# A change to a kernel

A Trainium2 kernel in Tile for eight cores. Each change is traced through the code before it is run; then its result is given, and at the end why.

## The reference

~~~python
import numpy as np
import jax
import jax.numpy as jnp
def _softmax(x, axis=-1):
    return jax.nn.softmax(x, axis=axis)
def _gelu(x):
    return jax.nn.gelu(x, approximate=True)
def _silu(x):
    return jax.nn.silu(x)
def _sigmoid(x):
    return jax.nn.sigmoid(x)
def _layernorm(x, axis=-1, eps=1e-05):
    m = jnp.mean(x, axis=axis, keepdims=True)
    v = jnp.var(x, axis=axis, keepdims=True)
    return (x - m) / jnp.sqrt(v + eps)
def _scatter_add(tgt, idx, src, axis=0):
    return tgt.at[idx].add(src)
def _segment_sum(src, seg, n):
    return jax.ops.segment_sum(src, seg, n)
kernel_name = 'mk_conv_preact_d1_conv_nchw64_r2_faa51e'
def setup_float32(seed: int=0):
    np.random.seed(seed)
    _w = jnp.asarray
    def _rec_inputs():
        import jax
        import jax.numpy as jnp
        _gk = jax.random.key(0)
        x = 7.22e-05 + 1 * jax.random.normal(jax.random.fold_in(_gk, 1), (32, 32, 32, 32), jnp.float32)
        return x
    x = _rec_inputs()
    def _L0_conv_setup():
        import jax, jax.numpy as jnp
        import numpy as np
        PS = 8
        E = 8
        def patchify(x, ps):
            B, C, h, w = x.shape
            nv, nh = (h // ps, w // ps)
            xp = jnp.pad(x, ((0, 0), (0, 0), (1, 1), (1, 1)))
            k = ps + 2
            iv = jnp.arange(nv)[:, None] * ps + jnp.arange(k)[None, :]
            ih = jnp.arange(nh)[:, None] * ps + jnp.arange(k)[None, :]
            win = xp[:, :, iv[:, None, :, None], ih[None, :, None, :]]
            return win.reshape(B * nv * nh, C, k, k)
        def unpatchify(y, h, w, ps):
            y = y[:, :, 1:-1, 1:-1]
            nv, nh = (h // ps, w // ps)
            C = y.shape[1]
            p = y.reshape(-1, C, nv * nh, ps * ps)
            B = p.shape[0]
            p = p.transpose(0, 1, 3, 2)
            p = p.reshape(B, C, ps, ps, nv, nh)
            p = p.transpose(0, 1, 4, 2, 5, 3)
            return p.reshape(B, C, h, w)
        key = jax.random.key(0)
        k1, k2, k3 = jax.random.split(key, 3)
        C = 32
        x = jax.random.normal(k1, (32, C, 32, 32), dtype=jnp.float32)
        Wg = jax.random.normal(k2, (C, E), dtype=jnp.float32) * 0.05
        bg = jnp.zeros((E,), dtype=jnp.float32)
        Wexp = jax.random.normal(k3, (E, C, C, 3, 3), dtype=jnp.float32) * 0.05
        bexp = jnp.zeros((E, C), dtype=jnp.float32)
        return {'x': x, 'Wg': Wg, 'bg': bg, 'Wexp': Wexp, 'bexp': bexp}
    _L0_conv_all = _L0_conv_setup()
    _L0_conv_in = {k: v for k, v in _L0_conv_all.items() if k in ('Wg', 'bg', 'Wexp', 'bexp')}
    del _L0_conv_all
    return {'x': x, 'L0_conv_Wg': _L0_conv_in['Wg'], 'L0_conv_bg': _L0_conv_in['bg'], 'L0_conv_Wexp': _L0_conv_in['Wexp'], 'L0_conv_bexp': _L0_conv_in['bexp']}
def reference_float32(x, L0_conv_Wg, L0_conv_bg, L0_conv_Wexp, L0_conv_bexp):
    import jax
    import jax.numpy as jnp
    def _L0_conv_ref(x, Wg, bg, Wexp, bexp):
        import jax, jax.numpy as jnp
        import numpy as np
        PS = 8
        E = 8
        def patchify(x, ps):
            B, C, h, w = x.shape
            nv, nh = (h // ps, w // ps)
            xp = jnp.pad(x, ((0, 0), (0, 0), (1, 1), (1, 1)))
            k = ps + 2
            iv = jnp.arange(nv)[:, None] * ps + jnp.arange(k)[None, :]
            ih = jnp.arange(nh)[:, None] * ps + jnp.arange(k)[None, :]
            win = xp[:, :, iv[:, None, :, None], ih[None, :, None, :]]
            return win.reshape(B * nv * nh, C, k, k)
        def unpatchify(y, h, w, ps):
            y = y[:, :, 1:-1, 1:-1]
            nv, nh = (h // ps, w // ps)
            C = y.shape[1]
            p = y.reshape(-1, C, nv * nh, ps * ps)
            B = p.shape[0]
            p = p.transpose(0, 1, 3, 2)
            p = p.reshape(B, C, ps, ps, nv, nh)
            p = p.transpose(0, 1, 4, 2, 5, 3)
            return p.reshape(B, C, h, w)
        B, C, H, W = x.shape
        v_pad = PS - H % PS
        h_pad = PS - W % PS
        x = jnp.pad(x, ((0, 0), (0, 0), (0, v_pad), (0, h_pad)))
        h, w = (x.shape[2], x.shape[3])
        patched = patchify(x, PS)
        feat = patched.mean(axis=(2, 3))
        logits = feat @ Wg + bg
        probs = jax.nn.softmax(logits, axis=-1)
        routing = jax.nn.one_hot(jnp.argmax(logits, axis=-1), E, dtype=probs.dtype) * probs
        def expert(w_, b_):
            y = jax.lax.conv_general_dilated(patched, w_, (1, 1), 'SAME', dimension_numbers=('NCHW', 'OIHW', 'NCHW'))
            return jax.nn.relu(y + b_[None, :, None, None])
        outs = jax.vmap(expert)(Wexp, bexp)
        combined = jnp.einsum('ne,encij->ncij', routing, outs)
        y = unpatchify(combined, h, w, PS)
        return y[:, :, :H, :W]
    def _gn(v, G=32, eps=1e-05):
        B_, C_, H_, W_ = v.shape
        g = v.reshape(B_, G, C_ // G, H_, W_)
        m = jnp.mean(g, axis=(2, 3, 4), keepdims=True)
        s = jnp.var(g, axis=(2, 3, 4), keepdims=True)
        return ((g - m) / jnp.sqrt(s + eps)).reshape(v.shape)
    def _ln_c(v, eps=1e-06):
        m = jnp.mean(v, axis=1, keepdims=True)
        s = jnp.var(v, axis=1, keepdims=True)
        return (v - m) / jnp.sqrt(s + eps)
    def _ln_t(v, eps=1e-05):
        m = jnp.mean(v, axis=-1, keepdims=True)
        s = jnp.var(v, axis=-1, keepdims=True)
        return (v - m) / jnp.sqrt(s + eps)
    def _to_tokens(v):
        B_, C_, H_, W_ = v.shape
        return v.reshape(B_, C_, H_ * W_).transpose(0, 2, 1)
    def _from_tokens(t, like):
        B_, C_, H_, W_ = like.shape
        return t.transpose(0, 2, 1).reshape(B_, C_, H_, W_)
    x = x + _L0_conv_ref(_gn(x), L0_conv_Wg, L0_conv_bg, L0_conv_Wexp, L0_conv_bexp)
    return x
_drawn_inputs = setup_float32
def setup_float32(seed=0):
    import zlib
    import numpy as np
    out = dict(_drawn_inputs(seed))
    spreads = {'L0_conv_bg': (0.0, 0.1), 'L0_conv_bexp': (0.0, 0.8)}
    factors = {}
    for name, (base, spread) in spreads.items():
        noise = np.random.default_rng([zlib.crc32(name.encode()), seed]).standard_normal(out[name].shape)
        drawn = base * np.exp(spread * noise) if base else spread * noise
        out[name] = jnp.asarray(drawn.astype(out[name].dtype))
    for name, factor in factors.items():
        out[name] = (out[name] * factor).astype(out[name].dtype)
    return out
def setup_inputs():
    return {k: jnp.asarray(v).astype(jnp.bfloat16) for k, v in setup_float32(0).items()}
def reference(**inputs):
    out = reference_float32(**{k: v.astype(jnp.float32) for k, v in inputs.items()})
    return jax.tree.map(lambda v: v.astype(jnp.bfloat16), out)
~~~

## The kernel

This version passes the check below.

~~~python
import numpy as np
import ml_dtypes
import concourse.tile as tile
import concourse.bass as bass
from concourse import mybir
from concourse.libnrt import (
    PhysicalAddress,
    get_dma_mask_from_physical,
    logical_to_physical_core_id,
)
BF = mybir.dt.bfloat16
F32 = mybir.dt.float32
A = mybir.AluOpType
AF = mybir.ActivationFunctionType
AX = mybir.AxisListType
def input_shard_spec():
    return {"x": (("core_a", "core_b", "hbm"), None, None, None)}
CH = (0, 8, 17, 25)
FIN = (((0, 0), (1, 0), (1, 1), (2, 1), (3, 1)), ((3, 0), (0, 0), (1, 0), (1, 1), (2, 1)))
def _consts():
    eye = np.eye(128, dtype=np.float32)
    c8 = np.zeros((128, 8), np.float32)
    ind = np.zeros((128, 8, 5, 5), np.float32)
    seln = np.zeros((128, 2, 100), np.float32)
    dmask = np.zeros((128, 2, 25), np.float32)
    cnt = np.zeros((128, 5, 5), np.float32)
    for p in range(128):
        c8[p, p % 8] = 1.0
        for k in range(8):
            h, w = (128 * k + p) // 32, (128 * k + p) % 32
            for nv in range(5):
                for nh in range(5):
                    if 8 * nv - 1 <= h <= 8 * nv + 8 and 8 * nh - 1 <= w <= 8 * nh + 8:
                        ind[p, k, nv, nh] = 1.0
        b, c0 = p // 32, p % 32
        for n0 in range(25):
            m = 25 * c0 + n0
            dn = m // 32 - (25 * c0) // 32
            dmask[p, dn, n0] = 0.01
            n = m // 32
            q = 0 if n < 8 else 1 if n < 17 else 2
            seln[p, dn, 4 * CH[q] + b * (CH[q + 1] - CH[q]) + n - CH[q]] = 1.0
    cnt[:] = ind.sum(axis=(0, 1))[None]
    tie = np.tile(np.arange(8, 0, -1, dtype=np.float32), (128, 1))
    cf = np.concatenate(
        [seln.reshape(128, 200), cnt.reshape(128, 25), dmask.reshape(128, 50), tie], axis=1
    )
    sel = np.zeros((128, 2, 5, 4, 32), np.float32)
    s12 = np.zeros((128, 2, 4, 64), np.float32)
    for k in range(2):
        for t, (g, s) in enumerate(FIN[k]):
            for p in range(128):
                if g == 3:
                    if p // 32 % 2 != 1:
                        continue
                    m = 384 + p % 32 - 400 * k
                else:
                    m = 32 * (13 * k + 4 * g) + p - 400 * k
                if 200 * s <= m < 200 * s + 200 and m % 5 < 4 and m % 25 < 20:
                    o = 4 * (m // 25 - 8 * s) + m % 25 // 5
                    sel[p, k, t, m % 5, o] = 1.0
                    if g == 3:
                        s12[p, k, m % 5, 32 * (p // 64) + o] = 1.0
    perm = np.zeros((128, 128), np.float32)
    for p in range(128):
        perm[p, 64 * (p // 32 % 2) + 32 * (p // 64) + p % 32] = 1.0
    sel = np.concatenate([sel.reshape(128, 1280), s12.reshape(128, 512)], axis=1)
    cb = np.concatenate([eye, c8, ind.reshape(128, 200), perm], axis=1)
    bf = ml_dtypes.bfloat16
    return cb.astype(bf), cf.astype(np.float32), sel.astype(bf)
def kernel(tc, ins, outs):
    nc = tc.nc
    x, wexp, bexp = ins["x"], ins["L0_conv_Wexp"], ins["L0_conv_bexp"]
    wg, bg = ins["L0_conv_Wg"], ins["L0_conv_bg"]
    out = outs[0]
    cb_np, cf_np, sel_np = _consts()
    cbd = nc.inline_tensor(cb_np, name="cbd")
    seld = nc.inline_tensor(sel_np, name="seld")
    cfd = nc.inline_tensor(cf_np, name="cfd")
    V, S, G, T = nc.vector, nc.scalar, nc.gpsimd, nc.tensor
    ond = nc.inline_tensor(np.ones((1, 10000), ml_dtypes.bfloat16), name="ond")
    D = nc.dram_tensor("win_scratch", [800, 400], BF)
    D2 = nc.dram_tensor("wg_scratch", [3200, 8], BF)
    E = mybir.EngineType
    with (
        tc.sbuf_pool(name="sb", bufs=1) as sb,
        tc.psum_pool(name="pc", bufs=6) as pc,
        tc.psum_pool(name="pf", bufs=2) as pf,
        tc.manual_schedule(engines={E.PE, E.Activation, E.DVE, E.Pool, E.SP}),
    ):
        def bank():
            return pc.tile([128, 512], F32, name="ps")
        xt = sb.tile([128, 1024], BF, name="xt")
        cb = sb.tile([128, 464], BF, name="cb")
        cf = sb.tile([128, 283], F32, name="cf")
        wt = sb.tile([128, 576], BF, name="wt")
        wr = sb.tile([128, 2, 3, 97], BF, name="wr")
        wgs = sb.tile([128, 25, 8], BF, name="wgs")
        bgr = sb.tile([100, 8], BF, name="bgr")
        xwt = sb.tile([128, 5, 5, 104], BF, name="xw")
        xw = xwt[:, :, :, 0:100].rearrange("p v h (r c) -> p v h r c", r=10)
        selt = sb.tile([128, 1792], BF, name="sel")
        s12 = selt[:, 1280:1792].rearrange("p (k h m) -> p k h m", k=2, h=4)
        sel = selt[:, 0:1280].rearrange("p (k t h m) -> p k t h m", k=2, t=5, h=4)
        Y = sb.tile([128, 7, 256], BF, name="Y")
        xr = sb.tile([128, 2, 2, 256], BF, name="xr")
        Z = sb.tile([97, 25, 4, 10, 10], BF, name="Z")
        warm = sb.tile([128, 2], F32, name="warm")
        wv = wexp.rearrange("e co ci kh kw -> (e co ci kh kw)").rearrange(
            "(ec r f) -> r ec f", r=2, f=576
        )
        bv = bexp.rearrange("e co -> (e co)").rearrange("(ec r q) -> r ec q", r=2, q=2)
        wb = sb.tile([128, 2], BF, name="wb")
        xrv = x.rearrange("(h l) (k c) (v i) w -> k l (c v) h (i w)", l=2, k=2, v=4)
        V.memset(warm[:], 0.0)
        eps = sb.tile([128, 1], F32, name="eps")
        V.memset(eps[:], 1e-5)
        S.activation(warm[:, 1:2], warm[:, 0:1], AF.Sqrt)
        for k in range(2):
            nc.sync.dma_start(
                out=xt[:, 512 * k:512 * k + 512],
                in_=x.rearrange("b c h w -> (b c) (h w)")[:, 512 * k:512 * k + 512],
            )
        nc.sync.dma_start(out=cb[:], in_=cbd[:, :])
        nc.sync.dma_start(
            out=D2[:, :].rearrange("(n c) e -> n (c e)", n=100),
            in_=wg[:, :].rearrange("c e -> (c e)").unsqueeze(0).to_broadcast([100, 256]),
        )
        nc.sync.dma_start(out=cf[:], in_=cfd[:, :])
        for r in range(2):
            nc.sync.dma_start(out=wt[64 * r:64 * r + 64, 0:576], in_=wv[r])
        nc.sync.dma_start(out=wgs[:], in_=D2[:, :].rearrange("(p n) e -> p n e", n=25))
        nc.sync.dma_start(out=selt[:], in_=seld[:, :])
        V.memset(xwt[:].rearrange("p v h f -> p (v h f)"), 0.0)
        V.memset(Y[:, 6, :], 0.0)
        nc.gpsimd.dma_start(out=bgr[:], in_=bg[:].unsqueeze(0).to_broadcast([100, 8]))
        nc.gpsimd.dma_start(
            out=Z[96:97].rearrange("p n b r c -> p (n b r c)"), in_=ond[:, :]
        )
        for k in range(2):
            for l in range(2):
                nc.gpsimd.dma_start(out=xr[64 * l:64 * l + 64, k], in_=xrv[k, l])
        nc.gpsimd.dma_start(out=wb[:], in_=bv)
        eye = cb[:, 0:128]
        c8 = cb[:, 128:136]
        perm = cb[:, 336:464]
        ind = cb[:, 136:336].rearrange("p (k n) -> p k n", k=8)
        seln = cf[:, 0:200].rearrange("p (d n) -> p d n", d=2)
        cnt = cf[:, 200:225]
        dmask = cf[:, 225:275].rearrange("p (d n) -> p d n", d=2)
        tie = cf[0:100, 275:283]
        xT = sb.tile([128, 8, 128], BF, name="xT")
        st = sb.tile([128, 2, 6], F32, name="st")
        mv = sb.tile([128, 2], F32, name="mv")
        sd = sb.tile([128, 1], F32, name="sd")
        rs = sb.tile([128, 1], F32, name="rs")
        nmr = sb.tile([128, 1], F32, name="nmr")
        nm = sb.tile([128, 1], F32, name="nm")
        Fc = sb.tile([128, 25], F32, name="Fc")
        xps = []
        for k2 in range(2):
            ps = bank()
            xps.append(ps)
            for k in range(4):
                kk = 4 * k2 + k
                T.matmul(
                    ps[:, 128 * k:128 * k + 128], xt[:, 128 * kk:128 * kk + 128], eye,
                    start=(k == 0), stop=(k == 3), skip_group_check=True,
                )
        for k in range(2):
            V.bn_stats(out=st[:, k, :], in_=xt[:, 512 * k:512 * k + 512])
        V.bn_aggr(out=mv[:], in_=st[:])
        def xt_evac(k2):
            S.activation(
                xT[:, 4 * k2:4 * k2 + 4, :],
                xps[k2][:].rearrange("p (k m) -> p k m", k=4),
                AF.Copy,
            )
        S.activation(sd[:], mv[:, 1:2], AF.Sqrt, bias=eps[:])
        xt_evac(0)
        V.reciprocal(rs[:], sd[:])
        xv = xt[:].rearrange("p (v r h j) -> p v h r j", v=4, r=8, h=4)
        def norm(eng, o_, i_):
            eng.tensor_scalar(
                out=o_, in0=i_, scalar1=mv[:, 0:1], scalar2=rs[:], op0=A.subtract, op1=A.mult
            )
        G_halo = (xw[:, 0:4, 0:3, 1:9, 9], xv[:, :, 1:4, :, 0])
        norm(G, *G_halo)
        norm(V, xw[:, 0, 0:4, 1:9, 1:9], xv[:, 0])
        V.tensor_scalar(
            out=nmr[:], in0=mv[:, 0:1], scalar1=rs[:], scalar2=-1.0, op0=A.mult, op1=A.mult
        )
        for nv in range(1, 3):
            norm(V, xw[:, nv, 0:4, 1:9, 1:9], xv[:, nv])
        xt_evac(1)
        S.activation(xw[:, 3, 0:4, 1:9, 1:9], xv[:, 3], AF.Identity, bias=nmr[:], scale=rs[:])
        norm(V, xw[:, 0:4, 1:5, 1:9, 0], xv[:, :, :, :, 7])
        Fp = bank()
        for k in range(8):
            T.matmul(Fp[:, 0:25], xT[:, k, :], ind[:, k, :], start=(k == 0), stop=(k == 7))
        V.tensor_scalar(out=nm[:], in0=mv[:, 0:1], scalar1=-1.0, scalar2=None, op0=A.mult)
        V.tensor_copy(xw[:, 1:5, :, 0, :], xw[:, 0:4, :, 8, :])
        S.activation(xw[:, 0:3, :, 9, :], xw[:, 1:4, :, 1, :], AF.Copy)
        S.activation(warm[:, 1:2], sd[:], AF.Exp)
        V.scalar_tensor_tensor(
            out=Fc[:], in0=cnt, scalar=nm[:], in1=Fp[:, 0:25], op0=A.mult, op1=A.add
        )
        wps = bank()
        def warmup(n_, w=16):
            for _ in range(n_):
                T.matmul(
                    wps[:, 0:w], eye, xt[:, 0:w], start=True, stop=True,
                    skip_group_check=True,
                )
        fps = {}
        def fbank(k, *ss):
            bk = pf.tile([128, 512], F32, name="fp")
            for s in ss:
                fps[k, s] = bk
        def resid(k, *ss, first=True):
            bk = fps[k, ss[0]]
            o, w = 64 * ss[0], 64 * len(ss)
            T.matmul(
                bk[o:o + w, :], perm[:, o:o + w], xr[:, k].rearrange("p h f -> p (h f)"),
                start=first, stop=False, skip_group_check=True, tile_position=(0, o),
            )
        fbank(0, 0, 1)
        resid(0, 0, 1)
        fbank(1, 0)
        resid(1, 0)
        warmup(36)
        Dw = D[:, :].rearrange("(c n) (b f) -> b c n f", n=25, b=4)
        Dr = D[:, :].rearrange("(n c) f -> c n f", c=32)
        nc.gpsimd.dma_start(
            out=Dw[:, :, 24], in_=xwt[:, 4, 4, 0:100],
        )
        for kw in range(3):
            for qq in range(2):
                G.tensor_copy(
                    wr[:, qq, kw, 0:96].rearrange("p (h c) -> p h c", h=3),
                    wt[:, 288 * qq:288 * qq + 288].rearrange(
                        "p (c h w) -> p w h c", h=3, w=3
                    )[:, kw],
                )
        G.tensor_copy(wr[:, :, 1, 96], wb[:])
        for k, (c0, c1) in enumerate(((0, 11), (11, 32))):
            for b in range(4):
                nc.sync.dma_start(
                    out=Dw[b, c0:c1, 0:24],
                    in_=xwt[32 * b + c0:32 * b + c1, :, :, 0:100].rearrange(
                        "p v h f -> p (v h) f"
                    )[:, 0:24],
                )
        for n0, n1 in ((0, 8), (8, 17), (17, 25)):
            for kh in range(3):
                nc.sync.dma_start(
                    out=Z[32 * kh:32 * kh + 32, n0:n1].rearrange("p n b r c -> p n (b r c)")[
                        :, :, 0:380
                    ],
                    in_=Dr[:, n0:n1, 10 * kh:10 * kh + 380],
                )
        Fm = sb.tile([128, 2, 25], F32, name="Fm")
        V.scalar_tensor_tensor(
            out=Fm[:], in0=Fc[:].unsqueeze(1).to_broadcast([128, 2, 25]), scalar=rs[:],
            in1=dmask, op0=A.mult, op1=A.mult,
        )
        pr1 = sb.tile([128, 2, 8, 25], F32, name="pr1")
        V.tensor_tensor(
            out=pr1[:],
            in0=Fm[:].unsqueeze(2).to_broadcast([128, 2, 8, 25]),
            in1=wgs[:].rearrange("p n e -> p e n").unsqueeze(1).to_broadcast([128, 2, 8, 25]),
            op=A.mult,
        )
        pr2 = sb.tile([128, 2, 8], F32, name="pr2")
        V.tensor_reduce(out=pr2[:], in_=pr1[:], axis=AX.X, op=A.add)
        lgp = bank()
        for d in range(2):
            T.matmul(
                lgp[0:100, 0:8], seln[:, d, :], pr2[:, d, :], start=(d == 0), stop=(d == 1)
            )
        warmup(3, 512)
        warmup(10)
        lgn = sb.tile([100, 8], F32, name="lgn")
        V.scalar_tensor_tensor(
            out=lgn[:], in0=lgp[0:100, 0:8], scalar=-1.0, in1=bgr[:],
            op0=A.mult, op1=A.subtract,
        )
        nmx = sb.tile([100, 1], F32, name="nmx")
        V.tensor_reduce(out=nmx[:], in_=lgn[:], axis=AX.X, op=A.min)
        ex = sb.tile([100, 8], F32, name="ex")
        sm = sb.tile([100, 1], F32, name="sm")
        S.activation(ex[:], lgn[:], AF.Exp, bias=nmx[:], scale=-1.0, accum_out=sm[:])
        eqt = sb.tile([100, 8], F32, name="eqt")
        V.scalar_tensor_tensor(
            out=eqt[:], in0=lgn[:], scalar=nmx[:], in1=tie, op0=A.is_le, op1=A.mult
        )
        m2 = sb.tile([100, 1], F32, name="m2")
        V.tensor_reduce(out=m2[:], in_=eqt[:], axis=AX.X, op=A.max)
        pr = sb.tile([100, 1], F32, name="pr")
        V.reciprocal(pr[:], sm[:])
        ohr = sb.tile([100, 2, 8, 8], BF, name="ohr")
        V.tensor_scalar(
            out=ohr[:],
            in0=eqt[:].unsqueeze(1).unsqueeze(3).to_broadcast([100, 2, 8, 8]),
            scalar1=m2[:], scalar2=None, op0=A.is_equal,
        )
        dg = sb.tile([100, 100], BF, name="dg")
        S.activation(dg[:], eye[0:100, 0:100], AF.Copy, scale=pr[:])
        ohp = bank()
        T.matmul(ohp[:, 0:100], ohr[:].rearrange("p r e c -> p (r e c)"), dg[:])
        warmup(1, 512)
        BD = [sb.tile([128, 8, 4 * (CH[q + 1] - CH[q])], BF, name=f"BD{q}") for q in range(3)]
        WS = [
            sb.tile([97, 3, 4 * (CH[q + 1] - CH[q]), 32], BF, name=f"WS{q}") for q in range(3)
        ]
        def block_diag(q):
            n_ = 4 * (CH[q + 1] - CH[q])
            V.tensor_tensor(
                out=BD[q][:],
                in0=ohp[:, 4 * CH[q]:4 * CH[q] + n_].unsqueeze(1).to_broadcast([128, 8, n_]),
                in1=c8.unsqueeze(2).to_broadcast([128, 8, n_]),
                op=A.mult,
            )
        def wsel(n, b):
            q = 0 if n < 8 else 1 if n < 17 else 2
            return WS[q], b * (CH[q + 1] - CH[q]) + n - CH[q]
        recv = sb.tile([128, 2, 8, 2, 256], BF, name="recv")
        load = [0, 300]
        def evac(cols, dst, src):
            a, v = load[0] + 51 + cols * 0.834, load[1] + 65 + cols * 1.042
            if a <= v:
                S.activation(dst, src, AF.Copy)
                load[0] = a
            else:
                V.tensor_copy(dst, src)
                load[1] = v
        def select(q, kw):
            np_ = 4 * (CH[q + 1] - CH[q])
            rows = 97 if kw == 1 else 96
            w = 8 * np_
            both = 2 * w <= 512
            for qqs in ([(0, 1)] if both else [(0,), (1,)]):
                pss = [bank() for _ in range(2)]
                for i, qq in enumerate(qqs):
                    for r in range(2):
                        T.matmul(
                            pss[r][0:rows, w * i:w * i + w],
                            wr[64 * r:64 * r + 64, qq, kw, 0:rows],
                            BD[q][64 * r:64 * r + 64, :, :],
                            start=True, stop=True, skip_group_check=True,
                            tile_position=(64 * r, 0),
                        )
                for r in range(2):
                    src = pss[r][0:rows, 0:w * len(qqs)].rearrange(
                        "p (s c n) -> p s c n", s=len(qqs), c=8
                    )
                    dst = WS[q][0:rows, kw, :, :].rearrange("p n (c s) -> p s c n", s=4)[
                        :, 2 * r + qqs[0]:2 * r + qqs[0] + len(qqs)
                    ]
                    evac(w * len(qqs), dst, src)
        def conv_pairs(k, g):
            yp = [bank(), bank()]
            for b in range(4):
                for kw in range(3):
                    rows = 97 if kw == 1 else 96
                    for t in range(2):
                        n = 4 * g + 2 * t
                        ws, i = wsel(13 * k + n, b)
                        T.matmul(
                            yp[t][64 * t:64 * t + 64, 128 * b:128 * b + 128],
                            ws[0:rows, kw, i:i + 2, :].rearrange("p n c -> p (n c)"),
                            Z[0:rows, 13 * k + n:13 * k + n + 2, b, 0:8, kw:kw + 8],
                            start=(kw == 0), stop=(kw == 2), skip_group_check=True,
                            tile_position=(0, 64 * t),
                        )
            for q in range(4):
                src = yp[q // 2][32 * q:32 * q + 32, :].rearrange(
                    "p (b n f) -> p n b f", b=4, n=2
                )[:, q % 2]
                dst = Y[32 * q:32 * q + 32, 3 * k + g, :].rearrange("p (b f) -> p b f", b=4)
                relu(S if q < 2 else V, dst, src)
        def relu(eng, dst, src):
            if eng is S:
                S.activation(dst, src, AF.Relu)
            else:
                V.tensor_scalar(out=dst, in0=src, scalar1=0.0, scalar2=None, op0=A.max)
        def conv_lanes(k, g, *engs, hs=(0, 1)):
            nb = 2
            for h in hs:
                eng = engs[h]
                yp = bank()
                for b in range(nb * h, nb * h + nb):
                    for kw in range(3):
                        rows = 97 if kw == 1 else 96
                        for j in range(4):
                            n = 4 * g + j
                            c = 64 * (b - nb * h)
                            T.matmul(
                                yp[32 * j:32 * j + 32, c:c + 64],
                                wsel(13 * k + n, b)[0][0:rows, kw, wsel(13 * k + n, b)[1], :],
                                Z[0:rows, 13 * k + n, b, 0:8, kw:kw + 8],
                                start=(kw == 0), stop=(kw == 2), skip_group_check=True,
                                tile_position=(0, 32 * j),
                            )
                w = 64 * nb
                relu(eng, Y[:, 3 * k + g, w * h:w * h + w], yp[:, 0:w])
        def mm_lanes(la, k, g, b, c):
            for kw in range(3):
                rows = 97 if kw == 1 else 96
                for j in range(4):
                    n = 13 * k + 4 * g + j
                    ws, i = wsel(n, b)
                    T.matmul(
                        la[32 * j:32 * j + 32, c:c + 64],
                        ws[0:rows, kw, i, :],
                        Z[0:rows, n, b, 0:8, kw:kw + 8],
                        start=(kw == 0), stop=(kw == 2), skip_group_check=True,
                        tile_position=(0, 32 * j),
                    )
        def mm_pairs(yp, k, g, b, c):
            for kw in range(3):
                rows = 97 if kw == 1 else 96
                for t in range(2):
                    n = 13 * k + 4 * g + 2 * t
                    ws, i = wsel(n, b)
                    T.matmul(
                        yp[t][64 * t:64 * t + 64, c:c + 128],
                        ws[0:rows, kw, i:i + 2, :].rearrange("p n c -> p (n c)"),
                        Z[0:rows, n:n + 2, b, 0:8, kw:kw + 8],
                        start=(kw == 0), stop=(kw == 2), skip_group_check=True,
                        tile_position=(0, 64 * t),
                    )
        def pair_evac(yp, k, g, b0, b1):
            nb = b1 - b0
            for q in range(4):
                src = yp[q // 2][32 * q:32 * q + 32, 0:128 * nb].rearrange(
                    "p (b n f) -> p n b f", b=nb, n=2
                )[:, q % 2]
                dst = Y[32 * q:32 * q + 32, 3 * k + g, 64 * b0:64 * b1].rearrange(
                    "p (b f) -> p b f", b=nb
                )
                relu(S if q < 2 else V, dst, src)
        def conv_mixed(k, g):
            la, yp = bank(), [bank(), bank()]
            for b in range(2, 4):
                mm_pairs(yp, k, g, b, 128 * (b - 2))
            for b in range(2):
                mm_lanes(la, k, g, b, 64 * b)
            pair_evac(yp, k, g, 2, 4)
            relu(S, Y[:, 3 * k + g, 0:128], la[:, 0:128])
        def conv_half(k, g):
            la, yp = bank(), [bank(), bank()]
            mm_lanes(la, k, g, 2, 0)
            mm_pairs(yp, k, g, 3, 0)
            relu(V, Y[:, 3 * k + g, 128:192], la[:, 0:64])
            pair_evac(yp, k, g, 3, 4)
        def conv12():
            yp = bank()
            for h in range(2):
                for kw in range(3):
                    rows = 97 if kw == 1 else 96
                    for l in range(2):
                        b = 2 * h + l
                        T.matmul(
                            yp[64 * l:64 * l + 64, 64 * h:64 * h + 64],
                            WS[1][0:rows, kw, 9 * b + 3:9 * b + 5, :].rearrange(
                                "p n c -> p (n c)"
                            ),
                            Z[0:rows, 12, b, 0:8, kw:kw + 8],
                            start=(kw == 0), stop=(kw == 2), skip_group_check=True,
                            tile_position=(0, 64 * l),
                        )
            for l in range(2):
                p = 64 * l + 32
                S.activation(
                    Y[p:p + 32, 6, 0:128], yp[p:p + 32, 0:128],
                    AF.Relu,
                )
        def fin(*jobs, hs=None, first=()):
            for nh in range(4):
                c0, c1 = 0, 2
                if hs is not None and nh < 3:
                    c0, c1 = hs, hs + 1
                elif hs == 0:
                    continue
                for k, g, s in jobs:
                    for l in range(1 if g == 3 else 2):
                        o, w = 64 * s + 32 * l, 64 if g == 3 else 32
                        T.matmul(
                            fps[k, s][o:o + w, :].rearrange(
                                "p (b i m j) -> p m b i j", b=2, i=8, m=4
                            )[:, nh, c0:c1],
                            s12[:, k, nh, :] if g == 3 else sel[:, k, FIN[k].index((g, s)), nh, :],
                            Y[:, 6, 0:128]
                            if g == 3
                            else Y[:, 3 * k + g, :].rearrange(
                                "p (h l f) -> p l h f", h=2, l=2
                            )[:, l, c0:c1],
                            start=(k, g, s) in first, stop=True, skip_group_check=True,
                            tile_position=(0, o),
                        )
        PIECES = ((0, 0), (0, 1), (1, 0), (1, 1))
        def ship(k, s):
            load[0] += 478
            S.activation(
                recv[64 * s:64 * s + 64, k, 0].rearrange("p h f -> p (h f)"),
                fps[k, s][64 * s:64 * s + 64, :], AF.Copy,
            )
        with tc.collective(
            replica_groups=[list(range(8))], shared_outs=[recv[:]], sems=4
        ) as cc:
            for q in range(3):
                block_diag(q)
            for kw in range(3):
                select(0, kw)
            select(1, 0)
            select(1, 1)
            conv_lanes(0, 0, S, V)
            conv_lanes(0, 1, S, V)
            select(1, 2)
            fin((0, 0, 0))
            fin((0, 1, 0), (0, 1, 1))
            ship(0, 0)
            select(2, 0)
            conv12()
            conv_lanes(0, 2, S, V)
            select(2, 1)
            select(2, 2)
            fin((0, 3, 1), (1, 3, 0))
            fin((0, 2, 1))
            ship(0, 1)
            conv_mixed(1, 0)
            conv_lanes(1, 1, V, S)
            fin((1, 0, 0))
            fin((1, 1, 0), hs=0)
            fin((1, 1, 0), hs=1)
            ship(1, 0)
            conv_lanes(1, 2, V, V, hs=(0,))
            conv_half(1, 2)
            fbank(1, 1)
            resid(1, 1)
            fin((1, 1, 1))
            fin((1, 2, 1))
            ship(1, 1)
            for arm in tc.SwitchCoreId([E.Pool], n=512):
                r = arm.logical % 8
                base = arm.logical - r
                if r == 0:
                    cc.wait_entry_barrier(synchronizes=[])
                    continue
                tgt = logical_to_physical_core_id(base, arm.node_id_4 & 1, trn_type="TRN2")
                mask = get_dma_mask_from_physical(arm.pa.phys, tgt)
                pa = PhysicalAddress.from_phys(tgt)
                for i, (k, s) in enumerate(PIECES):
                    p = 64 * s
                    cc.remote_dma(
                        recv[p:p + 64, k, r], recv[p:p + 64, k, 0], remote_sem=cc.sems[i],
                        pid=pa.pnc, routing_id=pa.rid, dma_engine_mask=mask,
                    )
            ov = out.rearrange(
                "(r h l) (k p) (v i) w -> k l p v (r h) (i w)", r=8, h=2, l=2, k=2, v=4
            )
            for arm in tc.SwitchCoreId([E.Pool, E.SP], n=512):
                if arm.logical % 8 != 0:
                    continue
                for i, (k, s) in enumerate(PIECES):
                    cc.wait_inc(
                        cc.sems[i], 16 * 3 + 8 * 4,
                        acquire=[recv[64 * s:64 * s + 64, k]],
                    )
                    for l in range(2):
                        p = 64 * s + 32 * l
                        nc.sync.dma_start(
                            out=ov[k, l, 8 * s:8 * s + 8].rearrange(
                                "p v r f -> (p v) r f"
                            ),
                            in_=recv[p:p + 32, k].rearrange("p r h f -> p (r h) f"),
                        )
~~~

## The check

Each version is built for the chip and then run in the instruction-level simulator with its race detector on. The run must end, and the outputs must be finite and agree with the reference within bounds. A version can fail by a data race, a semaphore race, a deadlock, NaN or inf, wrong values, a read of memory that it has not written, or a refusal by the build. The simulator fills memory that was never written with NaN and refuses most reads of bytes that still belong to an earlier tile. Tile gives a tile its slot at its first write; tiles of one tag take their slots in the order in which the code first writes them, while other ready work may be reordered; a deadlock over slots is found when the kernel is built.

## Change 1, to the kernel above

~~~diff
--- before.py
+++ after.py
@@ -531,15 +531,15 @@
             ship(0, 1)
             conv_mixed(1, 0)
             conv_lanes(1, 1, V, S)
+            fbank(1, 1)
             fin((1, 0, 0))
             fin((1, 1, 0), hs=0)
             fin((1, 1, 0), hs=1)
             ship(1, 0)
+            fin((1, 1, 1), first=((1, 1, 1),))
             conv_lanes(1, 2, V, V, hs=(0,))
             conv_half(1, 2)
-            fbank(1, 1)
-            resid(1, 1)
-            fin((1, 1, 1))
+            resid(1, 1, first=False)
             fin((1, 2, 1))
             ship(1, 1)
             for arm in tc.SwitchCoreId([E.Pool], n=512):
~~~

### Trace

1. Hunk by hunk.
 - `fbank(1, 1)` moves up to just after `conv_lanes(1, 1, V, S)`. It touches tag `fp` of pool `pf` (2 slots) and key `fps[1, 1]`.
 - `fin((1, 1, 1), first=((1, 1, 1),))` moves ahead of `conv_lanes(1, 2, ...)` and gains `start=True`. It writes bank `fps[1,1]`, partitions 64–127.
 - `resid(1, 1, first=False)` now follows that `fin` and has `start=False`. `fin((1, 2, 1))` and `ship(1, 1)` stay in place.

2. Slots of tag `fp`. The tiles in order of first write are (0,0/1), (1,0) and (1,1). The third needs the first tile's slot, whose last reader is the ScalarE copy in `ship(0, 1)`. That copy comes earlier in the code than the new first write, which is the moved `fin` after `ship(1, 0)`. Nothing that `ship(0, 1)` needs depends on the third tile, so there is no cycle. `fps[1, 1]` is set before `fin` looks it up.

3. Inputs of the moved `fin`. It reads `Y[:, 4, :]`, since 3·1+1 = 4. Both halves of that are written by `conv_lanes(1, 1, V, S)`, columns 0–127 and 128–255. `FIN[1].index((1, 1))` is 3, so `sel[:, 1, 3, nh, :]` exists. Both sources are written before the read.

4. Which columns and partitions does each matmul write? `hs` is None, so `c0, c1 = 0, 2` for every `nh`. The view `"p (b i m j) -> p m b i j"` with b=2, i=8, m=4 gives j = 8, and `[:, nh, 0:2]` covers 128 of the 512 columns. The four `nh` values take disjoint columns that together fill the bank. For g = 1, `l` is 0 and 1, with o = 64 and 96 and w = 32, so each `l` owns one quadrant.

5. What does `start=(k, g, s) in first` do? It is True for all eight matmuls, not only for the first in each quadrant. The Trainium skill's PSUM page states that a `first_mm` matmul clears the written bits of the whole 2 KiB bank over the quadrants it writes, keeping the data, then sets bits on its own columns. By hand for quadrant 64–95:
 - nh=0: bits clear everywhere, then set on the m=0 columns.
 - nh=1: bits of m=0 are cleared (data kept); set on m=1.
 - nh=2: bits of m=1 are cleared; set on m=2.
 - nh=3: bits of m=2 are cleared; set on m=3 only.

 Quadrant 96–127 goes the same way with l=1.

6. What does the following `resid` do? It writes `bk[64:128, :]`, all 512 columns, with `start=False`. Where the bit is set (m=3) it adds. Where it is clear (m=0, 1, 2) it overwrites. The same page says that a matmul without `first_mm` overwrites where the bit is clear, with no error raised. So the partial result of job (1,1,1) is lost for nh 0, 1 and 2, and is kept for nh 3.

7. Was the lost term zero anyway? In `_consts`, k=1, g=1 gives m = 32·17 + p − 400 = 144 + p. For s=1, m runs from 200 to 271 (p = 56..127), kept where m % 5 < 4 and m % 25 < 20. m = 200 gives row `m % 5` = 0 and o = 0, so `sel[56, 1, 3, 0, 0]` is 1. The values 201 and 202 fill nh 1 and 2. The rows m//25 − 8 run over 0, 1 and 2, so several output rows carry ReLU conv output that now vanishes. The term is not zero: ReLU outputs with a spread bias and a routing probability.

8. Is anything unwritten read? After `resid` every bit of partitions 64–127 is set and every column holds finite data of this tile. The adds at m=3 land on columns that this tile wrote. `fin((1, 2, 1))` then accumulates normally, and `ship(1, 1)` reads only partitions 64–127. No NaN and no stale tile arises.

9. Neighbours. The moved matmuls sit on TensorE with row position 0 as before, and column positions 64 and 96. `ship(1, 0)` reads the other `fp` slot, hence a different bank. `skip_group_check=True` is on each of these matmuls. Semaphores, remote DMAs and the `wait_inc` counts are untouched.

10. Weighing. Slots, ordering and operands close. The certain fault, on any schedule, is the repeated `start=True` over `nh`, which leaves bits clear on three quarters of the columns that `resid(1, 1, first=False)` then overwrites. The output would hold x without the conv term at those places in piece (1, 1): finite and wrong. The remaining uncertainty is only whether that error exceeds the bounds, which are not printed.

Verdict before the run: it gives wrong values (chance of passing: 4 in 100).

### Result

The version gave wrong values.

~~~text
AssertionError: relative error 2.208044e-02 > 2e-2
assert 0.02208043538780051 < 0.02
~~~

## Trying a fix

Step 5 found this fault: `start=(k, g, s) in first` is true at every `nh`. The relative error 2.208044e-02 against 2e-2 is its result in piece (1, 1). Only the `nh == 0` matmul of each quadrant may start, so the flag must test that too.

~~~diff
--- before.py
+++ after.py
@@ -497,5 +497,5 @@
                                 "p (h l f) -> p l h f", h=2, l=2
                             )[:, l, c0:c1],
-                            start=(k, g, s) in first, stop=True, skip_group_check=True,
+                            start=(k, g, s) in first and nh == 0, stop=True, skip_group_check=True,
                             tile_position=(0, o),
                         )
~~~

The `nh == 0` matmuls at o = 64 and 96 each clear their own quadrant. The later `nh` find clear bits, overwrite and set them, so all 512 columns are set before `resid(1, 1, first=False)` adds x. This is the idiom that the `xps` matmuls already use with `start=(k == 0)`. No slot, count or order changes. The new summation order alters fp32 rounding only slightly, so a second, hidden fault is the main risk. Chance of passing: 95 in 100.

The patched version passed the check.

The run confirms that testing `nh == 0` is enough for the check; the patched version was not run on a chip. The patch cures the fault and gives up nothing of the change: the moved `fin` still comes before `resid(1, 1, first=False)`, with no order added. No other printed call passes `first` to `fin`, so no other place needs mending. The pass does not measure how much rounding the new summation order alters.

## Why change 1 failed

By the Trainium skill's PSUM page, a `first_mm` matmul clears the written bits of the whole 2 KiB bank over the quadrants it writes, not only of its own columns. Before the change, `resid(1, 1)` opened the bank once over all 512 columns, and every `fin` ran with an empty `first`. A chip would be harmed: the page reports this clearing as measured on trn2, with no error raised.

The trace in hindsight. The forecast was right. Step 5 decided it, with step 6 drawing the overwrite; the slot, operand and column checks of steps 2, 3 and 4 hold when recounted. Step 10 overstates the damage: "The output would hold x without the conv term at those places", meaning three quarters of the columns. Only o = 0 to 11 of 32 rows per quadrant, at `nh` 0 to 2, lose it, about 7 % of the output; rows 12 to 31 still receive their conv term from `fin((1, 2, 1))`. The result settles the doubt left open there: the error does exceed the bound, narrowly. No step named a second fault, and the patched version showed none.

To carry over. When a change moves the `start=True` of a PSUM accumulation onto a loop of matmuls over column slices of one bank, check whether every trip sets it and whether a later `start=False` matmul covers the earlier trips' columns: each start clears the written bits of the whole bank in its quadrants.
